# A change to a kernel

A Trainium2 kernel in raw Bass. Each change is traced through the code before it is run; then its result is given, and at the end why.

## The inputs

From the reference program:

~~~python
kernel_name = 'mk_xattn_seq_d1_seqx_r2_fdf5a8'
~~~

The reference program's inputs, by name, type and shape:

~~~text
x: float32 [2, 2048, 512]
ctx_1024: float32 [2, 77, 512]
mask_BxSxS2_bk0: bool [2, 2048, 77]
L0_xattn_qn_w: float32 [512]
L0_xattn_qn_b: float32 [512]
L0_xattn_cn_w: float32 [512]
L0_xattn_cn_b: float32 [512]
L0_xattn_n2_w: float32 [512]
L0_xattn_n2_b: float32 [512]
L0_xattn_q_w: float32 [512, 512]
L0_xattn_kv_w: float32 [512, 1024]
L0_xattn_proj_w: float32 [512, 512]
L0_xattn_proj_b: float32 [512]
L0_xattn_fc1_w: float32 [512, 2048]
L0_xattn_fc1_b: float32 [2048]
L0_xattn_fc2_w: float32 [2048, 512]
L0_xattn_fc2_b: float32 [512]
~~~

## The kernel

This version passes the check below. Parts that the changes do not touch are left out, as marked.

~~~python
import concourse.bass as bass
from concourse import mybir
F32 = mybir.dt.float32
F32R = mybir.dt.float32r
U8 = mybir.dt.uint8
ALU = mybir.AluOpType
ACT = mybir.ActivationFunctionType
AX = mybir.AxisListType
P = 128
EPS = 1e-5
FLT_MAX = 3.4028234663852886e38
HI, LO = 0, 1
PRODUCTS = ((HI, HI), (LO, HI), (HI, LO))
class Unit:
    def __init__(self, q, u):
        self.q, self.u = q, u
    def plus(self, d):
        return Unit(self.q + (self.u + d) // 2, (self.u + d) % 2)
    def slot(self):
        return (self.q % 2) * 2 + self.u
class Count:
    def __init__(self, nc, name, per, start=0):
        self.sem, self.per, self.start = nc.alloc_semaphore(name), per, start
    def after(self, unit, i):
        return unit.q * (2 * self.per) + (unit.u * self.per + self.start + i + 1)
    def wait(self, eng, unit, i):
        value = self.after(unit, i)
        if isinstance(value, int) and value <= self.start:
            return
        eng.wait_ge(self.sem, value)
def build_block(nc, x, ctx, mask, qn_w, qn_b, cn_w, cn_b, n2_w, n2_b, q_w, kv_w, proj_w, proj_b,
                fc1_w, fc1_b, fc2_w, fc2_b, out):
    B, N, C = x.shape
    M = ctx.shape[1]
    HID = fc1_w.shape[1]
    H = 16
    D = C // H
    SCALE = D ** -0.5
    KT = C // P
    HG = P // D
    GM = HG * M
    UT = 2
    UN = UT * P
    NU = B * N // UN
    NC = -(-GM // P)
    CH0 = [c * (GM - P) // (NC - 1) for c in range(NC)]
    CH0[-1] = GM - P
    SB = 512
    ST = SB // P
    NS = B * N // SB
    JT = HID // P
    assert B == 2 and N % UN == 0 and NU % 2 == 0 and NU >= 8 and NS % 2 == 0 and NS >= 4
    x_v = x.rearrange("b (n t p) c -> b p n t c", t=UT, p=P)
    mask_v = mask.rearrange("b (n t p) m -> b p n t m", t=UT, p=P)
    x2_dram = nc.dram_tensor("x2_scratch", [B * N, C], F32, kind="Internal").ap()
    x2_units = x2_dram.rearrange("(b n t p) c -> b p n t c", b=B, t=UT, p=P)
# ... lines 57 to 62 left out
    def at(name, shape, dt, offset=None):
        size = 1 if dt is U8 else 4
        for s in shape[1:]:
            size *= s
        if offset is None:
            offset = top[0]
            top[0] += (size + 31) // 32 * 32
        return nc.alloc_sbuf_tensor_at(name, shape, dt, offset=offset)
    ident = at("ident", [P, P], F32)
    cols = at("cols", [P, 40], F32)
    qbias = at("qbias", [P, KT], F32)
    mhalf = at("mhalf", [P, 4], F32)
    wscale = at("wscale", [P, KT], F32)
    region1 = top[0]
    wq = [at(f"wq{s}", [P, KT, C], F32R) for s in "hl"]
    kbd = [at(f"kbd{s}", [P, B, KT, GM], F32R) for s in "hl"]
    xT = [at(f"xT{s}", [P, KT, UN], F32R) for s in "hl"]
    qT = [at(f"qT{s}", [P, KT, UN], F32R) for s in "hl"]
    xhat = at("xhat", [P, UT, C], F32)
    wp = [at(f"wp{s}", [P, KT, C], F32R) for s in "hl"]
    vbd = [at(f"vbd{s}", [P, B, KT * NC, P], F32R) for s in "hl"]
    S = at("S", [P, 2, UT, H * M], F32)
    PT = [at(f"PT{s}", [P, 2, NC, UN], F32R) for s in "hl"]
    aT = [at(f"aT{s}", [P, KT, UN], F32R) for s in "hl"]
    xr = at("xr", [P, 4, UT, C], F32)
    projb = at("projb", [P, C], F32)
    mask_in = at("mask_in", [P, 2, UT, M], U8)
    negm = at("negm", [P, 2, UT, M], F32)
    bnst = at("bnst", [P, UT, 6], F32)
    mv = at("mv", [P, UT, 2], F32)
    veps = at("veps", [P, UT], F32)
    rstd = at("rstd", [P, UT], F32)
    region2 = top[0]
    kvw = at("kvw", [P, KT, 2 * C], F32)
    qraw = at("qraw", [P, KT, C], F32)
    praw = at("praw", [P, KT, C], F32)
    cx = at("cx", [P, B, C], F32)
    cxT = at("cxT", [P, KT, B, M], F32)
    vtok = [at(f"vtok{s}", [P, B, C], F32R) for s in "hl"]
    rows = at("rows", [40, P], F32)
    cbn = at("cbn", [P, B, 6], F32)
    cmv = at("cmv", [P, B, 2], F32)
    cve = at("cve", [P, B], F32)
    crs = at("crs", [P, B], F32)
    end0 = top[0]
    top[0] = region2
    x2_0 = at("x2_0", [P, ST, C], F32)
    hT_0 = [at(f"hT0{s}", [P, KT, SB], F32R) for s in "hl"]
    w1raw = at("w1raw", [P, 2, KT, P], F32)
    w2raw = at("w2raw", [P, 2, C], F32)
    hhat = at("hhat", [P, C], F32)
    fc2b = at("fc2b", [P, C], F32)
    gT_start = top[0]
    gT = [at(f"gT{s}", [P, 4, SB], F32R) for s in "hl"]
    gT_end = top[0]
    hbn = at("hbn", [P, 6], F32)
    hmv = at("hmv", [P, 2], F32)
    hve = at("hve", [P, 1], F32)
    hrs = at("hrs", [P, 1], F32)
    end2 = top[0]
    top[0] = max(end0, gT_start)
    nmax = at("nmax", [P, 2, UT, H], F32)
    esum = at("esum", [P, 2, UT, H], F32)
    rsum = at("rsum", [P, 2, UT, H], F32)
    assert top[0] <= gT_end, (top[0], gT_start, gT_end, end0)
    top[0] = region1
    w1 = at("w1", [P, JT, 2, KT, P], F32R)
    w2 = at("w2", [P, JT, 2, C], F32R)
    x2_1 = at("x2_1", [P, ST, C], F32)
    hT_1 = [at(f"hT1{s}", [P, KT, SB], F32R) for s in "hl"]
    g = at("g", [P, SB], F32)
    assert top[0] <= region2 and max(end0, end2) <= 229344, (top[0], region2, end0, end2)
    x2 = [x2_0, x2_1]
    hT = [hT_0, hT_1]
    QNW, QNB, CNW, CNB, N2W, N2B, F1B = (4 * i for i in range(7))
    bank = [nc.alloc_psum_tensor(f"bank{i}", [P, 512], F32) for i in range(8)]
    bA, bS, bT, bV = bank[0:2], bank[2:4], bank[4:6], bank[6:8]
    bC, bF, bX = [bank[i] for i in (2, 3, 6, 7)], bank[0:2], bank[4]
    def sem(name):
        return nc.alloc_semaphore(name)
    d_rows, d_ctx, d_kw, d_vw, d_qw, d_pw, d_projb = (sem(f"d_{n}") for n in
                                                      ("rows", "ctx", "kw", "vw", "qw", "pw", "projb"))
    d_vbd = [sem("d_vbd0"), sem("d_vbd1")]
    d_x = [sem("d_x0"), sem("d_x1")]
    d_mask = [sem("d_mask0"), sem("d_mask1")]
    d_x2st = sem("d_x2st")
    p_ident, p_half, p_zero, p_crs = (sem(f"p_{n}") for n in ("ident", "half", "zero", "crs"))
    t_cols, v_cols, v_cve, v_ctx, t_ctxT, v_ctxT = (sem(n) for n in
                                                    ("t_cols", "v_cols", "v_cve", "v_ctx", "t_ctxT", "v_ctxT"))
    t_keys, a_keys, v_keys, t_vals, a_vals, v_vals = (sem(n) for n in
                                                      ("t_keys", "a_keys", "v_keys", "t_vals", "a_vals", "v_vals"))
    t_qbias, v_qbias, v_wscale, a_wq, v_wq, a_wp, v_wp = (sem(n) for n in ("t_qbias", "v_qbias", "v_wscale", "a_wq",
                                                                           "v_wq", "a_wp", "v_wp"))
    def count(name, per, start=0):
        return Count(nc, name, per, start)
    t_scores = count("t_scores", UT * KT)
    v_scores = count("v_scores", UT * KT, 2)
    v_max = count("v_max", UT)
    a_exp = count("a_exp", UT)
    v_rsum = count("v_rsum", UT)
    p_prob = count("p_prob", UT)
    t_probT = count("t_probT", KT * UT, 1)
    a_probT = count("a_probT", KT * UT)
    v_probT = count("v_probT", KT * UT, 2)
    t_av = count("t_av", KT, 2)
    a_av = count("a_av", KT)
    v_av = count("v_av", KT)
    t_proj = count("t_proj", UT, 1)
    v_res = count("v_res", UT, 2)
    t_xT = count("t_xT", UT)
    a_xT = count("a_xT", UT)
    v_xT = count("v_xT", UT)
    t_q = count("t_q", UT, 1)
    a_q = count("a_q", UT)
# ... lines 177 to 181 left out
    p_neg = count("p_neg", 1)
    counts1 = [v_scores, t_probT, v_probT, t_av, t_proj, v_res, t_q, v_q]
    d_w1 = [sem("d_w1_0"), sem("d_w1_1")]
    d_w2 = [sem("d_w2_0"), sem("d_w2_1")]
# ... lines 186 to 193 left out
    v_ghi = count("v_ghi", JT)
# ... lines 195 to 198 left out
    def f32(ap):
        return ap.bitcast(F32)
    def units(lo, hi, eng, body):
        with eng.Fori(lo // 2, hi // 2) as q:
            for u in range(2):
                body(Unit(q, u))
    def static(n):
        return Unit(n // 2, n % 2)
    LOOP = (0, NU - 6)
    NORM2 = {NU - 6 + t: t for t in range(ST)}
    SPLIT = {NU - 2: (0, 1), NU - 1: (2, 3)}
    W1_AHEAD = 4
    def pipeline(eng, step):
        step(static(-3), norm=True)
        step(static(-2), front=True, norm=True, prep="q")
        step(static(-1), scores=True, front=True, norm=True, prep="scores")
        units(*LOOP, eng, lambda k: step(k, back=True, scores=True, front=True, norm=True))
        for n in range(LOOP[1], NU):
            step(static(n), back=True, scores=n + 1 < NU, front=n + 2 < NU, norm=n + 3 < NU,
                 norm2=NORM2.get(n), split=SPLIT.get(n, ()))
    NORMS = [5 + 2 * t for t in range(ST)]
    assert NORMS[-1] + 2 < JT
    def blocks(eng, step):
        step(static(0), first=True)
        with eng.Fori(0, (NS - 2) // 2) as i:
            step(Unit(i, 1))
            step(Unit(i + 1, 0))
        step(static(NS - 1), last=True)
    last_unit = static(NU - 1)
    a_ctxT = sem("a_ctxT")
    s_chain = sem("v_chain")
    v_zero = sem("v_zero")
    p_less = count("p_less", 1)
    v_esum = count("v_esum", 1)
    def h_bank(n, t):
        return bA[0] if isinstance(n.q, int) and n.q == 0 and n.u == 0 else bX
    def load_row(eng, i):
        v = (qn_w, qn_b, cn_w, cn_b, n2_w, n2_b, fc1_b)[i]
        eng.dma_start(rows[4 * i:4 * i + v.shape[0] // P, :], v.rearrange("(k p) -> k p", p=P)).then_inc(d_rows, 16)
    def sync_program(sp):
        def load_x(n):
            sp.dma_start(xr[:, bass.ds(n.slot(), 1), :, :],
                         x_v[n.u][:, bass.ds(n.q, 1), :, :]).then_inc(d_x[n.u], 16)
        def load_mask(n):
            sp.dma_start(mask_in[:, n.u:n.u + 1, :, :],
                         mask_v[n.u][:, bass.ds(n.q, 1), :, :]).then_inc(d_mask[n.u], 16)
# ... lines 245 to 251 left out
        sp.wait_ge(d_x[0], 16)
        load_x(static(1))
        load_x(static(2))
        sp.wait_ge(d_x[1], 16)
        load_x(static(3))
        for n in (2, 3):
            p_neg.wait(sp, static(n - 2), 0)
            load_mask(static(n))
        sp.wait_ge(p_zero, 2)
        for b, part, h, c in ((b, part, h, c) for b in range(B) for part in (HI, LO) for h in range(HG) for c in range(NC)):
            if (part, h, c) == (HI, 0, 0):
                sp.wait_ge(v_vals, b + 1)
            own = 0 if c == 0 else CH0[c - 1] + P
            r0, r1 = max(h * M, own), min((h + 1) * M, CH0[c] + P)
            if r0 < r1:
                sp.dma_start(
                    f32(vbd[part][r0 - CH0[c]:r1 - CH0[c], b, :, :]).rearrange("p (g c) n -> p g c n", c=NC)[
                        :, :, c, h * D:(h + 1) * D],
                    f32(vtok[part][r0 - h * M:r1 - h * M, b, :]).rearrange("p (g n) -> p g n", g=KT)[
                        :, :, h * D:(h + 1) * D]).then_inc(d_vbd[b], 16)
        def step(k, more=True):
            v_res.wait(sp, k, UT - 1)
            sp.dma_start(x2_units[k.u][:, bass.ds(k.q, 1), :, :],
                         xr[:, bass.ds(k.slot(), 1), :, :]).then_inc(d_x2st, 16)
            if more:
                sp.wait_ge(d_x2st, k.q * 32 + (k.u * 16 + 16))
                load_x(k.plus(4))
                load_mask(k.plus(4))
        units(0, NU - 8, sp, step)
        def load_w1(j):
            if j >= 2:
                sp.wait_ge(v_w1, j - 1)
            sp.dma_start(w1raw[:, j % 2, :, :], fc1_v[j]).then_inc(d_w1[j % 2], 16)
        def load_w2(j):
            if j >= 2:
                sp.wait_ge(v_w2, j - 1)
            sp.dma_start(w2raw[:, j % 2, :], fc2_v[j]).then_inc(d_w2[j % 2], 16)
        def load_x2(s):
            sp.dma_start(x2[s.u][:, :, :].unsqueeze(1),
                         x2_blocks[:, bass.ds(s.q * 2 + s.u, 1), :, :]).then_inc(d_x2[s.u], 16)
        def store_out(s):
            v_out.wait(sp, s, ST - 1)
            sp.dma_start(out_blocks[:, bass.ds(s.q * 2 + s.u, 1), :, :],
                         x2[s.u][:, :, :].unsqueeze(1)).then_inc(d_out, 16)
            sp.wait_ge(d_out, s.q * 32 + (s.u * 16 + 16))
# ... lines 297 to 306 left out
        t_proj.wait(sp, last_unit, UT - 1)
        sp.wait_ge(d_x2st, 16 * NU)
        load_x2(static(1))
        for j in range(2, JT):
# ... lines 311 to 326 left out
    def gpsimd_program(pool):
        pool.memset(mhalf[:, :], -0.5).then_inc(p_half, 1)
        pool.memset(ident[:, :], 0.0).then_inc(p_ident, 1)
        pool.wait_ge(p_ident, 1)
        pool.affine_select(out=ident[:, :], in_=ident[:, :], compare_op=ALU.not_equal, fill=1.0, base=0,
                           pattern=[[-1, P]], channel_multiplier=1).then_inc(p_ident, 1)
        pool.wait_ge(p_half, 1)
        def power(dst, src, n):
            return pool.tensor_tensor(dst, src, mhalf[0:n, 0:src.shape[1]], ALU.pow)
        pool.wait_ge(v_cve, 1)
        power(crs[0:M, :], cve[0:M, :], M).then_inc(p_crs, 1)
        for t in vbd:
            pool.memset(f32(t[:, :, :, :]).rearrange("p a b c -> p (a b c)"), 0.0).then_inc(p_zero, 1)
        def may_negate(n):
            pool.wait_ge(d_mask[n.u], n.q * 16 + 16)
            v_scores.wait(pool, n.plus(-2), UT * KT - 1)
        def negative(n):
            pool.tensor_scalar(negm[:, n.u, :, :], mask_in[:, n.u, :, :], -FLT_MAX, 1.0, ALU.mult,
                               ALU.mult).then_inc(p_neg.sem, 1)
        def step(k, back=False, scores=False, front=False, norm=False, prep=None,
                 norm2=None, split=()):
            def add_projb(t):
                v = xr[:, bass.ds(k.slot(), 1), t, :]
                pool.tensor_tensor(v, v, projb[:, :].unsqueeze(1), ALU.add).then_inc(p_projb.sem, 1)
            if front:
                may_negate(k.plus(2))
            if back:
                add_projb(0)
            if front:
                negative(k.plus(2))
            if back:
                add_projb(1)
            if norm2 is not None:
                h_rstd(static(0), norm2)
            if scores:
                n = k.plus(1)
                v_max.wait(pool, n, 1)
                v = S[:, n.u, 1, :].rearrange("p (h m) -> p h m", h=H)
                pool.tensor_tensor(v, v, nmax[:, n.u, 1, :].unsqueeze(2).to_broadcast([P, H, M]),
                                   ALU.add).then_inc(p_less.sem, 1)
            if norm2 is not None:
                h_bias(static(0), norm2)
            if norm:
                n = k.plus(3)
                v_veps.wait(pool, n, 0)
                v_xhat.wait(pool, n.plus(-1), UT - 1)
                power(rstd[:, :], veps[:, :], P).then_inc(p_rstd.sem, 1)
            if scores:
                n = k.plus(1)
                for t in range(UT):
                    v_rsum.wait(pool, n, t)
                    v = S[:, n.u, t, :].rearrange("p (h m) -> p h m", h=H)
                    pool.tensor_tensor(v, v, rsum[:, n.u, t, :].unsqueeze(2).to_broadcast([P, H, M]),
                                       ALU.mult).then_inc(p_prob.sem, 1)
            if prep == "scores":
                pool.wait_ge(d_projb, 16)
        def h_rstd(n, t):
            v_hve.wait(pool, n, t)
            power(hrs[:, :], hve[:, :], P).then_inc(p_hrs.sem, 1)
        def h_bias(n, t):
            if isinstance(n.q, int) and n.q == 0 and n.u == 0 and t == 0:
                pool.wait_ge(d_fc2b, 16)
            v_hhat.wait(pool, n, t)
            v = x2[n.u][:, t, :]
            pool.tensor_tensor(v, v, fc2b[:, :], ALU.add).then_inc(p_fc2b.sem, 1)
        pipeline(pool, step)
        def step2(s, first=False, last=False):
            for j in range(JT):
                if not last and j in NORMS:
                    h_rstd(s.plus(1), NORMS.index(j))
                    h_bias(s.plus(1), NORMS.index(j))
        blocks(pool, step2)
    def scalar_program(act):
# ... lines 400 to 406 left out
        def keys_hi():
            act.wait_ge(t_keys, 1)
            act.wait_ge(v_zero, 2)
            for h2 in range(2):
                for h in range(HG):
                    r = slice(h * D, (h + 1) * D)
                    i = act.activation(kbd[HI][r, :, 2 * h2:2 * h2 + 2, h * M:(h + 1) * M].rearrange("p b g m -> p g b m"),
                                       bank[4 + h2][r, 0:4 * M].rearrange("p (g b m) -> p g b m", g=2, b=B), ACT.Copy)
            i.then_inc(a_keys, 1)
        def values_hi(b):
            act.wait_ge(t_vals, b + 1)
            act.activation(vtok[HI][0:M, b, :], bank[6 + b][0:M, :], ACT.Copy).then_inc(a_vals, 1)
        act.wait_ge(v_cols, 1)
        act.wait_ge(t_ctxT, 1)
        for k in range(KT):
            i = act.activation(cxT[:, k, 1, :], bank[3][:, k * M:(k + 1) * M], ACT.Identity,
                               bias=cols[:, CNB + k:CNB + k + 1], scale=cols[:, CNW + k:CNW + k + 1])
        i.then_inc(a_ctxT, 1)
        act.wait_ge(v_wscale, 1)
        act.wait_ge(d_qw, 16)
        for k in range(KT):
            act.activation(wq[HI][:, k, :], qraw[:, k, :], ACT.Copy, scale=wscale[:, k:k + 1]).then_inc(a_wq, 1)
        def step(k, back=False, scores=False, front=False, norm=False, prep=None,
                 norm2=None, split=()):
            b, s, f = k, k.plus(1), k.plus(2)
            def x_hi(t):
                t_xT.wait(act, f, t)
                t_q.wait(act, f.plus(-1), UT - 1)
                act.activation(xT[HI][:, :, t * P:(t + 1) * P], bA[t][:, :].rearrange("p (k n) -> p k n", k=KT),
                               ACT.Copy).then_inc(a_xT.sem, 1)
            def q_hi(h):
                t_q.wait(act, f, h)
                for m in (2 * h, 2 * h + 1):
                    i = act.activation(qT[HI][:, m, :], bA[h][:, (m % 2) * UN:(m % 2 + 1) * UN], ACT.Identity,
                                       bias=qbias[:, m:m + 1])
                i.then_inc(a_q.sem, 1)
            def prob_hi(g_):
                for t in range(UT):
                    i = g_ * UT + t
                    if t == 0:
                        t_av.wait(act, b, g_ - 2)
                    t_probT.wait(act, b, i)
                    act.activation(PT[HI][:, g_ % 2, :, t * P:(t + 1) * P],
                                   bT[i % 2][:, 0:NC * P].rearrange("p (c n) -> p c n", c=NC),
                                   ACT.Copy).then_inc(a_probT.sem, 1)
            def av_hi(g_):
                if g_ == 0:
                    t_proj.wait(act, b.plus(-1), UT - 1)
                t_av.wait(act, b, g_)
                act.activation(aT[HI][:, g_, :], bV[g_ % 2][:, 0:UN], ACT.Copy).then_inc(a_av.sem, 1)
            def exps(t, lo, hi):
                if lo == 0:
                    v_max.wait(act, s, t)
                for h in range(lo, hi):
                    v = S[:, s.u, t, h * M:(h + 1) * M]
                    i = act.activation(v, v, ACT.Exp, bias=nmax[:, s.u, t, h:h + 1],
                                       accum_out=esum[:, s.u, t, h:h + 1])
                if hi == H:
                    i.then_inc(a_exp.sem, 1)
            def exp_all(t):
                p_less.wait(act, s, 0)
                v = S[:, s.u, t, :]
                act.activation(v, v, ACT.Exp).then_inc(a_exp.sem, 1)
# ... lines 470 to 472 left out
            if prep == "q":
                keys_hi()
                act.wait_ge(d_pw, 16)
                act.activation(wp[HI][:, :, :], praw[:, :, :], ACT.Copy).then_inc(a_wp, 1)
            if split:
                w1_hi(split[0])
# ... lines 479 to 522 left out
        def w1_hi(j):
            act.wait_ge(d_w1[j % 2], 16 * (j // 2) + 16)
            if j == 0:
                t_q.wait(act, last_unit, UT - 1)
            if j == W1_AHEAD:
                t_proj.wait(act, last_unit, UT - 1)
            act.activation(w1[:, j, HI, :, :], w1raw[:, j % 2, :, :], ACT.Copy).then_inc(a_w1, 1)
        def w2_hi(j):
            act.wait_ge(d_w2[j % 2], 16 * (j // 2) + 16)
            if j == 0:
                t_proj.wait(act, last_unit, UT - 1)
            act.activation(w2[:, j, HI, :], w2raw[:, j % 2, :], ACT.Copy).then_inc(a_w2, 1)
        def h_hi(n, t):
            t_hT.wait(act, n, t)
            for k in range(KT):
                v = h_bank(n, t)[:, k * P:(k + 1) * P]
                i = act.activation(v, v, ACT.Identity,
                                   bias=cols[:, N2B + k:N2B + k + 1], scale=cols[:, N2W + k:N2W + k + 1])
            i.then_inc(a_hy.sem, 1)
            a_hy.wait(act, n, t)
            act.activation(hT[n.u][HI][:, :, t * P:(t + 1) * P],
                           h_bank(n, t)[:, :].rearrange("p (k n) -> p k n", k=KT), ACT.Copy).then_inc(a_hT.sem, 1)
        pipeline(act, step)
        def step2(s, first=False, last=False):
            if first:
                p_projb.wait(act, last_unit, UT - 1)
# ... lines 549 to 560 left out
    def vector_program(dve):
        for c in counts1:
            dve.sem_inc(c.sem, c.start)
        def zero_keys(part):
            dve.memset(f32(kbd[part][:, :, :, :]).rearrange("p a b c -> p (a b c)"), 0.0).then_inc(v_zero, 1)
        zero_keys(HI)
        dve.wait_ge(d_ctx, 16)
# ... lines 568 to 581 left out
        dve.wait_ge(t_cols, 1)
        dve.tensor_copy(cols[:, :], bank[7][:, 0:40]).then_inc(v_cols, 1)
        dve.wait_ge(v_cols, 1)
        dve.tensor_scalar(wscale[:, :], cols[:, QNW:QNW + KT], SCALE, None, ALU.mult).then_inc(v_wscale, 1)
# ... lines 586 to 591 left out
        def q_weights():
            dve.wait_ge(v_wscale, 1)
            for k in range(KT):
                dve.wait_ge(a_wq, k + 1)
                i = dve.scalar_tensor_tensor(out=wq[LO][:, k, :], in0=qraw[:, k, :], scalar=wscale[:, k:k + 1],
                                             in1=f32(wq[HI][:, k, :]), op0=ALU.mult, op1=ALU.subtract)
            i.then_inc(v_wq, 1)
        def q_bias():
            dve.wait_ge(t_qbias, 1)
            dve.tensor_scalar(qbias[:, :], bank[2][:, 0:KT], SCALE, None, ALU.mult).then_inc(v_qbias, 1)
        def keys_lo():
            dve.wait_ge(a_keys, 1)
            for h2 in range(2):
                for h in range(HG):
                    r = slice(h * D, (h + 1) * D)
                    i = dve.tensor_tensor(*(kbd[part][r, :, 2 * h2:2 * h2 + 2, h * M:(h + 1) * M].rearrange(
                        "p b g m -> p g b m") if part == LO else
                        bank[4 + h2][r, 0:4 * M].rearrange("p (g b m) -> p g b m", g=2, b=B) for part in (LO, HI)),
                        f32(kbd[HI][r, :, 2 * h2:2 * h2 + 2, h * M:(h + 1) * M]).rearrange("p b g m -> p g b m"),
                        ALU.subtract)
            i.then_inc(v_keys, 1)
        def values_lo(b):
            dve.wait_ge(a_vals, b + 1)
            dve.tensor_tensor(vtok[LO][0:M, b, :], bank[6 + b][0:M, :], f32(vtok[HI][0:M, b, :]),
                              ALU.subtract).then_inc(v_vals, 1)
        def proj_weights():
            dve.wait_ge(a_wp, 1)
            dve.tensor_tensor(wp[LO][:, :, :], praw[:, :, :], f32(wp[HI][:, :, :]), ALU.subtract).then_inc(v_wp, 1)
        def step(k, back=False, scores=False, front=False, norm=False, prep=None,
                 norm2=None, split=()):
            b, s, f, n = k, k.plus(1), k.plus(2), k.plus(3)
            def masked(t, g_):
                i = t * KT + g_
                if i == 0:
                    p_neg.wait(dve, s, 0)
                    t_probT.wait(dve, s.plus(-2), KT * UT - 1)
                t_scores.wait(dve, s, i)
                dve.tensor_tensor(S[:, s.u, t, g_ * GM:(g_ + 1) * GM].rearrange("p (h m) -> p h m", h=HG),
                                  bS[i % 2][:, 0:GM].rearrange("p (h m) -> p h m", h=HG),
                                  negm[:, s.u, t, :].unsqueeze(1).to_broadcast([P, HG, M]),
                                  ALU.add).then_inc(v_scores.sem, 1)
            def maximum(t):
                v_scores.wait(dve, s, (t + 1) * KT - 1)
                dve.tensor_reduce(nmax[:, s.u, t, :], S[:, s.u, t, :].rearrange("p (h m) -> p h m", h=H), AX.X,
                                  ALU.max, negate=True).then_inc(v_max.sem, 1)
            def x_lo(t):
                a_xT.wait(dve, f, t)
                v = slice(t * P, (t + 1) * P)
                dve.tensor_tensor(xT[LO][:, :, v], bA[t][:, :].rearrange("p (k n) -> p k n", k=KT),
                                  f32(xT[HI][:, :, v]), ALU.subtract).then_inc(v_xT.sem, 1)
            def q_lo(h):
                a_q.wait(dve, f, h)
                for m in (2 * h, 2 * h + 1):
                    i = dve.scalar_tensor_tensor(out=qT[LO][:, m, :], in0=bA[h][:, (m % 2) * UN:(m % 2 + 1) * UN],
                                                 scalar=qbias[:, m:m + 1], in1=f32(qT[HI][:, m, :]),
                                                 op0=ALU.add, op1=ALU.subtract)
                i.then_inc(v_q.sem, 1)
            def prob_lo(g_, tiles=range(UT)):
                for t in tiles:
                    i = g_ * UT + t
                    v = slice(t * P, (t + 1) * P)
                    a_probT.wait(dve, b, i)
                    dve.tensor_tensor(PT[LO][:, g_ % 2, :, v],
                                      bT[i % 2][:, 0:NC * P].rearrange("p (c n) -> p c n", c=NC),
                                      f32(PT[HI][:, g_ % 2, :, v]), ALU.subtract).then_inc(v_probT.sem, 1)
            def av_lo(g_):
                a_av.wait(dve, b, g_)
                dve.tensor_tensor(aT[LO][:, g_, :], bV[g_ % 2][:, 0:UN], f32(aT[HI][:, g_, :]),
                                  ALU.subtract).then_inc(v_av.sem, 1)
            def exp_sum():
                a_exp.wait(dve, s, 1)
                dve.tensor_reduce(esum[:, s.u, 1, :], S[:, s.u, 1, :].rearrange("p (h m) -> p h m", h=H), AX.X,
                                  ALU.add).then_inc(v_esum.sem, 1)
            def recip(t):
                if t == 1:
                    v_esum.wait(dve, s, 0)
                else:
                    a_exp.wait(dve, s, 0)
                dve.reciprocal(rsum[:, s.u, t, :], esum[:, s.u, t, :]).then_inc(v_rsum.sem, 1)
            def stats():
                dve.wait_ge(d_x[n.u], n.q * 16 + 16)
                for t in range(UT):
                    dve.bn_stats(bnst[:, t, :], xr[:, bass.ds(n.slot(), 1), t, :]).then_inc(v_bn.sem, 1)
            def variance():
                for t in range(UT):
                    dve.bn_aggr(mv[:, t, :], bnst[:, t, :]).then_inc(v_mv.sem, 1)
                v_mv.wait(dve, n, UT - 1)
                dve.tensor_scalar(veps[:, :], mv[:, :, 1], EPS, None, ALU.add).then_inc(v_veps.sem, 1)
            def normed():
                p_rstd.wait(dve, n, 0)
                for t in range(UT):
                    t_xT.wait(dve, n.plus(-1), t)
                    dve.tensor_scalar(xhat[:, t:t + 1, :], xr[:, bass.ds(n.slot(), 1), t, :], mv[:, t, 0:1],
                                      rstd[:, t:t + 1], ALU.subtract, ALU.mult).then_inc(v_xhat.sem, 1)
            def residual(t):
                t_proj.wait(dve, b, t)
                p_projb.wait(dve, b, t)
                v = xr[:, bass.ds(b.slot(), 1), t, :]
                dve.tensor_tensor(v, bV[t][:, :].unsqueeze(1), v, ALU.add).then_inc(v_res.sem, 1)
            if prep == "q":
                q_weights()
# ... lines 693 to 782 left out
        def w1_lo(j):
            dve.wait_ge(a_w1, j + 1)
            dve.tensor_tensor(w1[:, j, LO, :, :], w1raw[:, j % 2, :, :], f32(w1[:, j, HI, :, :]),
                              ALU.subtract).then_inc(v_w1, 1)
        def w2_lo(j):
            dve.wait_ge(a_w2, j + 1)
            dve.tensor_tensor(w2[:, j, LO, :], w2raw[:, j % 2, :], f32(w2[:, j, HI, :]),
                              ALU.subtract).then_inc(v_w2, 1)
        def h_stats(n, t):
            if t == 0:
                dve.wait_ge(d_x2[n.u], n.q * 16 + 16)
            dve.bn_stats(hbn[:, :], x2[n.u][:, t, :]).then_inc(v_hbn.sem, 1)
        def h_variance(n, t):
            dve.bn_aggr(hmv[:, :], hbn[:, :]).then_inc(v_hmv.sem, 1)
            v_hmv.wait(dve, n, t)
            dve.tensor_scalar(hve[:, :], hmv[:, 1:2], EPS, None, ALU.add).then_inc(v_hve.sem, 1)
        def h_normed(n, t):
            p_hrs.wait(dve, n, t)
            t_hT.wait(dve, n, t - 1)
            dve.tensor_scalar(hhat[:, :], x2[n.u][:, t, :], hmv[:, 0:1], hrs[:, 0:1], ALU.subtract,
                              ALU.mult).then_inc(v_hhat.sem, 1)
        def h_norm(n, t):
            h_stats(n, t)
            v_hbn.wait(dve, n, t)
            h_variance(n, t)
            h_normed(n, t)
        def h_lo(n, t):
            a_hT.wait(dve, n, t)
            v = slice(t * P, (t + 1) * P)
            dve.tensor_tensor(hT[n.u][LO][:, :, v], h_bank(n, t)[:, :].rearrange("p (k n) -> p k n", k=KT), f32(hT[n.u][HI][:, :, v]), ALU.subtract).then_inc(v_hT.sem, 1)
        pipeline(dve, step)
        def step2(s, first=False, last=False):
            def output(n, t):
                t_fc2.wait(dve, n, (JT - 1) * ST + t)
                p_fc2b.wait(dve, n, t)
                dve.tensor_tensor(x2[n.u][:, t, :], bC[t][:, :], x2[n.u][:, t, :], ALU.add).then_inc(v_out.sem, 1)
            for j in range(JT):
                a_gelu.wait(dve, s, j)
                t_fc2.wait(dve, s, (j - 3) * ST - 1)
                dve.tensor_copy(gT[HI][:, j % 4, :], g[:, :]).then_inc(v_ghi.sem, 1)
                norming = not last and j in NORMS
                if norming:
                    h_stats(s.plus(1), NORMS.index(j))
                    v_hbn.wait(dve, s.plus(1), NORMS.index(j))
                v_ghi.wait(dve, s, j)
                dve.tensor_tensor(gT[LO][:, j % 4, :], g[:, :], f32(gT[HI][:, j % 4, :]),
                                  ALU.subtract).then_inc(v_glo.sem, 1)
                if first:
                    w2_lo(j)
                if first and j + W1_AHEAD < JT:
                    w1_lo(j + W1_AHEAD)
                if not first and j == 1:
                    for t in range(ST):
                        output(s.plus(-1), t)
                if not last and j - 2 in NORMS:
                    h_lo(s.plus(1), NORMS.index(j - 2))
                if norming:
# ... lines 840 to 845 left out
    def tensor_program(pe):
# ... lines 847 to 852 left out
        pe.wait_ge(d_rows, 16 * 7)
        pe.transpose(bank[7][:, 0:40], rows[:, :], ident[0:40, 0:40]).then_inc(t_cols, 1)
        def q_bias():
            pe.wait_ge(v_cols, 1)
            pe.wait_ge(d_qw, 16)
            for m in range(KT):
                for k in range(KT):
                    i = pe.matmul(bank[2][:, m:m + 1], qraw[:, k, m * P:(m + 1) * P], cols[:, QNB + k:QNB + k + 1],
                                  start=(k == 0), stop=(k == KT - 1))
            i.then_inc(t_qbias, 1)
        def keys():
            pe.wait_ge(v_ctxT, 1)
            pe.wait_ge(a_ctxT, 1)
            pe.wait_ge(d_kw, 16)
            for g_ in range(KT):
                for k in range(KT):
                    i = pe.matmul(bank[4 + g_ // 2][:, (g_ % 2) * B * M:(g_ % 2 + 1) * B * M],
                                  kvw[:, k, g_ * P:(g_ + 1) * P], cxT[:, k, :, :].rearrange("p b m -> p (b m)"),
                                  start=(k == 0), stop=(k == KT - 1))
            i.then_inc(t_keys, 1)
        def values(b):
            pe.wait_ge(d_vw, 16)
            for k in range(KT):
                i = pe.matmul(bank[6 + b][0:M, :], cxT[:, k, b, :], kvw[:, k, C:2 * C],
                              start=(k == 0), stop=(k == KT - 1))
            i.then_inc(t_vals, 1)
        def step(k, back=False, scores=False, front=False, norm=False, prep=None,
                 norm2=None, split=()):
            b, s, f = k, k.plus(1), k.plus(2)
            def score(t, g_):
                i = t * KT + g_
                if i == 0:
                    v_q.wait(pe, s, UT - 1)
                v_scores.wait(pe, s, i - 2)
                for n, (w, d) in enumerate(PRODUCTS):
                    mm = pe.matmul(bS[i % 2][:, 0:GM], qT[d][:, g_, t * P:(t + 1) * P], kbd[w][:, s.u, g_, :],
                                   start=(n == 0), stop=(n == 2))
                mm.then_inc(t_scores.sem, 1)
            def x_T(t):
                v_xhat.wait(pe, f, t)
                v_q.wait(pe, f.plus(-1), t)
                if t == 0 and norm2:
                    v_hT.wait(pe, static(0), norm2 - 1)
                for c in range(KT):
                    mm = pe.transpose(bA[t][:, c * P:(c + 1) * P], xhat[:, t, c * P:(c + 1) * P], ident[:, :])
                mm.then_inc(t_xT.sem, 1)
            def q(m):
                if m == 0:
                    v_xT.wait(pe, f, UT - 1)
                n = 0
                for c in range(KT):
                    for w, d in PRODUCTS:
                        mm = pe.matmul(bA[m // 2][:, (m % 2) * UN:(m % 2 + 1) * UN], wq[w][:, c, m * P:(m + 1) * P],
                                       xT[d][:, c, :], start=(n == 0), stop=(n == 3 * KT - 1))
                        n += 1
                if m % 2:
                    mm.then_inc(t_q.sem, 1)
            def prob_T1(g_, t):
                i = g_ * UT + t
                if i == 0:
                    p_prob.wait(pe, b, UT - 1)
                v_probT.wait(pe, b, i - 2)
                for c in range(NC):
                    r = g_ * GM + CH0[c]
                    mm = pe.transpose(bT[i % 2][:, c * P:(c + 1) * P], S[:, b.u, t, r:r + P], ident[:, :])
                mm.then_inc(t_probT.sem, 1)
            def prob_T(g_):
                for t in range(UT):
                    prob_T1(g_, t)
            def av(g_):
                if g_ == 0:
                    pe.wait_ge(d_vbd[b.u], 16 * 12)
                v_probT.wait(pe, b, g_ * UT + UT - 1)
                if g_ < 2:
                    v_res.wait(pe, b.plus(-1), g_)
                else:
                    v_av.wait(pe, b, g_ - 2)
                n = 0
                for c in range(NC):
                    for w, d in PRODUCTS:
                        mm = pe.matmul(bV[g_ % 2][:, 0:UN], vbd[w][:, b.u, g_ * NC + c, :], PT[d][:, g_ % 2, c, :],
                                       start=(n == 0), stop=(n == 3 * NC - 1))
                        n += 1
                mm.then_inc(t_av.sem, 1)
            def proj(t):
                n = 0
                for c in range(KT):
                    if t == 0 and c in (0, KT - 1):
                        v_av.wait(pe, b, KT - 2 + (c > 0))
                    for w, d in PRODUCTS:
                        mm = pe.matmul(bV[t][:, :], aT[d][:, c, t * P:(t + 1) * P], wp[w][:, c, :],
                                       start=(n == 0), stop=(n == 3 * KT - 1))
                        n += 1
                mm.then_inc(t_proj.sem, 1)
            if prep == "q":
                keys()
# ... lines 949 to 1014 left out
            if back:
                proj(0)
                proj(1)
        def fc1(s, j, first=False, parts=range(KT)):
            if first:
                pe.wait_ge(v_w1, j + 1)
# ... lines 1021 to 1030 left out
            if parts[-1] == KT - 1:
                mm.then_inc(t_fc1.sem, 1)
        def h_T(n, t):
            v_hhat.wait(pe, n, t)
            if h_bank(n, t) is bX:
                v_hT.wait(pe, n, t - 1)
            else:
                v_q.wait(pe, static(NU - 4 + t), 0)
            for c in range(KT):
                mm = pe.transpose(h_bank(n, t)[:, c * P:(c + 1) * P], hhat[:, c * P:(c + 1) * P], ident[:, :])
            mm.then_inc(t_hT.sem, 1)
        pipeline(pe, step)
        def step2(s, first=False, last=False):
            def fc2(n, j):
                if first:
                    pe.wait_ge(v_w2, j + 1)
                v_glo.wait(pe, n, j)
                for t in range(ST):
                    if first and j == 0 and t == 0:
                        v_res.wait(pe, last_unit, UT - 1)
                    if j == 0:
                        v_out.wait(pe, n.plus(-1), t)
                    for i, (w, d) in enumerate(PRODUCTS):
                        mm = pe.matmul(bC[t][:, :], gT[d][:, j % 4, t * P:(t + 1) * P], w2[:, j, w, :],
                                       start=(j == 0 and i == 0), stop=(j == JT - 1 and i == 2))
                    mm.then_inc(t_fc2.sem, 1)
            for j in range(JT):
                if not first or j >= 2:
                    fc1(s, j, first)
                if j >= 2:
                    fc2(s, j - 2)
                elif not first:
                    fc2(s.plus(-1), JT - 2 + j)
                if not last and j - 1 in NORMS:
                    h_T(s.plus(1), NORMS.index(j - 1))
            if first:
                pe.wait_ge(v_w2, JT)
            if last:
# ... lines 1069 to 1077 left out
INPUTS = ["x", "ctx_1024", "mask_BxSxS2_bk0"] + [
    f"L0_xattn_{n}" for n in ("qn_w", "qn_b", "cn_w", "cn_b", "n2_w", "n2_b", "q_w", "kv_w", "proj_w", "proj_b",
                              "fc1_w", "fc1_b", "fc2_w", "fc2_b")]
def kernel(**inputs):
# ... lines 1082 to 1086 left out
    for name in INPUTS:
        a = np.ascontiguousarray(inputs[name])
        arrays[f"in_{name}"] = a
        args.append(nc.dram_tensor(f"in_{name}", a.shape, mybir.dt.from_np(a.dtype), kind="ExternalInput").ap())
    args.append(nc.dram_tensor("out_0", inputs["x"].shape, F32, kind="ExternalOutput").ap())
# ... lines 1092 to 1094 left out
~~~

## The check

Each version is built for the chip and then run in the instruction-level simulator with its race detector on. The run must end, and the outputs must be finite and agree with the reference within bounds. A version can fail by a data race, a semaphore race, a deadlock, NaN or inf, wrong values, a read of memory that it has not written, or a refusal by the build. The simulator fills memory that was never written with NaN and refuses most reads of bytes that still belong to an earlier tile. The race detector takes semaphore waits and drains, with what follows from them, as order. Queue order serves between TensorE's matmuls and transposes, except in the row-tile case below; on another engine it does not order a compute instruction's write after an earlier compute instruction's read, whatever the distance. It also counts as data races, when nothing orders them, two engines on one PSUM bank and 32-partition quadrant, reads included; two matmuls from different row tiles of one tiling mode into one bank and quadrant; and two Pool instructions in which different Q7 cores both read or both write the same 16 partitions, the cores being counted from each operand's start partition. A wait on an engine's compute instruction covers its earlier compute instructions. Most reads of SBUF or PSUM bytes last written under another tensor's name are refused, padding included.

## Change 1, to the kernel above

~~~diff
--- before.py
+++ after.py
@@ -42,9 +42,12 @@
     UT = 2
     UN = UT * P
     NU = B * N // UN
-    NC = -(-GM // P)
-    CH0 = [c * (GM - P) // (NC - 1) for c in range(NC)]
-    CH0[-1] = GM - P
+    START = [min(i * P, 2 * GM - P) for i in range(-(-2 * GM // P))]
+    CHUNKS = [[i for i, r in enumerate(START) if r < GM], [i for i, r in enumerate(START) if r + P > GM]]
+    NEW = [CHUNKS[0], [i for i in CHUNKS[1] if i not in CHUNKS[0]]]
+    NC = len(CHUNKS[0])
+    NP = 2 * NC + len(NEW[1])
+    assert len(CHUNKS[1]) == NC and NEW[1] == list(range(NC, len(START))) and KT == 4
     SB = 512
     ST = SB // P
     NS = B * N // SB
@@ -80,9 +83,9 @@
     qT = [at(f"qT{s}", [P, KT, UN], F32R) for s in "hl"]
     xhat = at("xhat", [P, UT, C], F32)
     wp = [at(f"wp{s}", [P, KT, C], F32R) for s in "hl"]
-    vbd = [at(f"vbd{s}", [P, B, KT * NC, P], F32R) for s in "hl"]
+    vbd = at("vbd", [P, B, 2, KT * NC, P], F32R)
     S = at("S", [P, 2, UT, H * M], F32)
-    PT = [at(f"PT{s}", [P, 2, NC, UN], F32R) for s in "hl"]
+    PT = [at(f"PT{s}", [P, NP, UN], F32R) for s in "hl"]
     aT = [at(f"aT{s}", [P, KT, UN], F32R) for s in "hl"]
     xr = at("xr", [P, 4, UT, C], F32)
     projb = at("projb", [P, C], F32)
@@ -98,7 +101,7 @@
     praw = at("praw", [P, KT, C], F32)
     cx = at("cx", [P, B, C], F32)
     cxT = at("cxT", [P, KT, B, M], F32)
-    vtok = [at(f"vtok{s}", [P, B, C], F32R) for s in "hl"]
+    vtok = at("vtok", [P, B, 2, C], F32R)
     rows = at("rows", [40, P], F32)
     cbn = at("cbn", [P, B, 6], F32)
     cmv = at("cmv", [P, B, 2], F32)
@@ -113,7 +116,7 @@
     hhat = at("hhat", [P, C], F32)
     fc2b = at("fc2b", [P, C], F32)
     gT_start = top[0]
-    gT = [at(f"gT{s}", [P, 4, SB], F32R) for s in "hl"]
+    gT = [[at(f"gT{s}{i}", [P, SB], F32R) for i in range(4 if s == "h" else 2)] for s in "hl"]
     gT_end = top[0]
     hbn = at("hbn", [P, 6], F32)
     hmv = at("hmv", [P, 2], F32)
@@ -131,6 +134,7 @@
     x2_1 = at("x2_1", [P, ST, C], F32)
     hT_1 = [at(f"hT1{s}", [P, KT, SB], F32R) for s in "hl"]
     g = at("g", [P, SB], F32)
+    gT[LO] += [at(f"gTl{i}", [P, SB], F32R) for i in range(2, 4)]
     assert top[0] <= region2 and max(end0, end2) <= 229344, (top[0], region2, end0, end2)
     x2 = [x2_0, x2_1]
     hT = [hT_0, hT_1]
@@ -164,7 +168,7 @@
     t_probT = count("t_probT", KT * UT, 1)
     a_probT = count("a_probT", KT * UT)
     v_probT = count("v_probT", KT * UT, 2)
-    t_av = count("t_av", KT, 2)
+    t_av = count("t_av", KT, 1)
     a_av = count("a_av", KT)
     v_av = count("v_av", KT)
     t_proj = count("t_proj", UT, 1)
@@ -224,6 +228,12 @@
             step(Unit(i, 1))
             step(Unit(i + 1, 0))
         step(static(NS - 1), last=True)
+    def slot(g_, i):
+        return (g_ // 2 * len(START) + i) % NP
+    def new_slots(g_):
+        i, n = slot(g_, NEW[g_ % 2][0]), len(NEW[g_ % 2])
+        assert i + n <= NP
+        return slice(i, i + n), n
     last_unit = static(NU - 1)
     a_ctxT = sem("a_ctxT")
     s_chain = sem("v_chain")
@@ -258,17 +268,18 @@
             p_neg.wait(sp, static(n - 2), 0)
             load_mask(static(n))
         sp.wait_ge(p_zero, 2)
-        for b, part, h, c in ((b, part, h, c) for b in range(B) for part in (HI, LO) for h in range(HG) for c in range(NC)):
-            if (part, h, c) == (HI, 0, 0):
-                sp.wait_ge(v_vals, b + 1)
-            own = 0 if c == 0 else CH0[c - 1] + P
-            r0, r1 = max(h * M, own), min((h + 1) * M, CH0[c] + P)
-            if r0 < r1:
-                sp.dma_start(
-                    f32(vbd[part][r0 - CH0[c]:r1 - CH0[c], b, :, :]).rearrange("p (g c) n -> p g c n", c=NC)[
-                        :, :, c, h * D:(h + 1) * D],
-                    f32(vtok[part][r0 - h * M:r1 - h * M, b, :]).rearrange("p (g n) -> p g n", g=KT)[
-                        :, :, h * D:(h + 1) * D]).then_inc(d_vbd[b], 16)
+        for b in range(B):
+            sp.wait_ge(v_vals, b + 1)
+            for odd, n, h in ((odd, n, h) for odd in range(2) for n in range(NC) for h in range(HG)):
+                i, row0 = CHUNKS[odd][n], odd * GM + h * M
+                own = 0 if i == 0 else START[i - 1] + P
+                r0, r1 = max(row0, own), min(row0 + M, START[i] + P)
+                if r0 < r1:
+                    sp.dma_start(
+                        f32(vbd[r0 - START[i]:r1 - START[i], b, :, :, :]).rearrange(
+                            "p t (a o c) n -> p (t a) o c n", o=2, c=NC)[:, :, odd, n, h * D:(h + 1) * D],
+                        f32(vtok[r0 - row0:r1 - row0, b, :, :]).rearrange(
+                            "p t (a o n) -> p (t a) o n", o=2, n=P)[:, :, odd, h * D:(h + 1) * D]).then_inc(d_vbd[b], 16)
         def step(k, more=True):
             v_res.wait(sp, k, UT - 1)
             sp.dma_start(x2_units[k.u][:, bass.ds(k.q, 1), :, :],
@@ -335,8 +346,8 @@
             return pool.tensor_tensor(dst, src, mhalf[0:n, 0:src.shape[1]], ALU.pow)
         pool.wait_ge(v_cve, 1)
         power(crs[0:M, :], cve[0:M, :], M).then_inc(p_crs, 1)
-        for t in vbd:
-            pool.memset(f32(t[:, :, :, :]).rearrange("p a b c -> p (a b c)"), 0.0).then_inc(p_zero, 1)
+        for b in range(B):
+            pool.memset(f32(vbd[:, b, :, :, :]).rearrange("p a b c -> p (a b c)"), 0.0).then_inc(p_zero, 1)
         def may_negate(n):
             pool.wait_ge(d_mask[n.u], n.q * 16 + 16)
             v_scores.wait(pool, n.plus(-2), UT * KT - 1)
@@ -415,7 +426,7 @@
             i.then_inc(a_keys, 1)
         def values_hi(b):
             act.wait_ge(t_vals, b + 1)
-            act.activation(vtok[HI][0:M, b, :], bank[6 + b][0:M, :], ACT.Copy).then_inc(a_vals, 1)
+            act.activation(vtok[0:M, b, HI, :], bank[6 + b][0:M, :], ACT.Copy).then_inc(a_vals, 1)
         act.wait_ge(v_cols, 1)
         act.wait_ge(t_ctxT, 1)
         for k in range(KT):
@@ -443,11 +454,14 @@
             def prob_hi(g_):
                 for t in range(UT):
                     i = g_ * UT + t
-                    if t == 0:
-                        t_av.wait(act, b, g_ - 2)
+                    if i == 0:
+                        t_av.wait(act, b.plus(-1), KT - 1)
+                    if i == (KT - 1) * UT:
+                        t_av.wait(act, b, 0)
                     t_probT.wait(act, b, i)
-                    act.activation(PT[HI][:, g_ % 2, :, t * P:(t + 1) * P],
-                                   bT[i % 2][:, 0:NC * P].rearrange("p (c n) -> p c n", c=NC),
+                    slots, n = new_slots(g_)
+                    act.activation(PT[HI][:, slots, t * P:(t + 1) * P],
+                                   bT[i % 2][:, 0:n * P].rearrange("p (c n) -> p c n", c=n),
                                    ACT.Copy).then_inc(a_probT.sem, 1)
             def av_hi(g_):
                 if g_ == 0:
@@ -612,7 +626,7 @@
             i.then_inc(v_keys, 1)
         def values_lo(b):
             dve.wait_ge(a_vals, b + 1)
-            dve.tensor_tensor(vtok[LO][0:M, b, :], bank[6 + b][0:M, :], f32(vtok[HI][0:M, b, :]),
+            dve.tensor_tensor(vtok[0:M, b, LO, :], bank[6 + b][0:M, :], f32(vtok[0:M, b, HI, :]),
                               ALU.subtract).then_inc(v_vals, 1)
         def proj_weights():
             dve.wait_ge(a_wp, 1)
@@ -651,9 +665,9 @@
                     i = g_ * UT + t
                     v = slice(t * P, (t + 1) * P)
                     a_probT.wait(dve, b, i)
-                    dve.tensor_tensor(PT[LO][:, g_ % 2, :, v],
-                                      bT[i % 2][:, 0:NC * P].rearrange("p (c n) -> p c n", c=NC),
-                                      f32(PT[HI][:, g_ % 2, :, v]), ALU.subtract).then_inc(v_probT.sem, 1)
+                    slots, n = new_slots(g_)
+                    dve.tensor_tensor(PT[LO][:, slots, v], bT[i % 2][:, 0:n * P].rearrange("p (c n) -> p c n", c=n),
+                                      f32(PT[HI][:, slots, v]), ALU.subtract).then_inc(v_probT.sem, 1)
             def av_lo(g_):
                 a_av.wait(dve, b, g_)
                 dve.tensor_tensor(aT[LO][:, g_, :], bV[g_ % 2][:, 0:UN], f32(aT[HI][:, g_, :]),
@@ -819,13 +833,13 @@
             for j in range(JT):
                 a_gelu.wait(dve, s, j)
                 t_fc2.wait(dve, s, (j - 3) * ST - 1)
-                dve.tensor_copy(gT[HI][:, j % 4, :], g[:, :]).then_inc(v_ghi.sem, 1)
+                dve.tensor_copy(gT[HI][j % 4][:, :], g[:, :]).then_inc(v_ghi.sem, 1)
                 norming = not last and j in NORMS
                 if norming:
                     h_stats(s.plus(1), NORMS.index(j))
                     v_hbn.wait(dve, s.plus(1), NORMS.index(j))
                 v_ghi.wait(dve, s, j)
-                dve.tensor_tensor(gT[LO][:, j % 4, :], g[:, :], f32(gT[HI][:, j % 4, :]),
+                dve.tensor_tensor(gT[LO][j % 4][:, :], g[:, :], f32(gT[HI][j % 4][:, :]),
                                   ALU.subtract).then_inc(v_glo.sem, 1)
                 if first:
                     w2_lo(j)
@@ -912,9 +926,9 @@
                 if i == 0:
                     p_prob.wait(pe, b, UT - 1)
                 v_probT.wait(pe, b, i - 2)
-                for c in range(NC):
-                    r = g_ * GM + CH0[c]
-                    mm = pe.transpose(bT[i % 2][:, c * P:(c + 1) * P], S[:, b.u, t, r:r + P], ident[:, :])
+                for n, c in enumerate(NEW[g_ % 2]):
+                    r = g_ // 2 * 2 * GM + START[c]
+                    mm = pe.transpose(bT[i % 2][:, n * P:(n + 1) * P], S[:, b.u, t, r:r + P], ident[:, :])
                 mm.then_inc(t_probT.sem, 1)
             def prob_T(g_):
                 for t in range(UT):
@@ -928,9 +942,9 @@
                 else:
                     v_av.wait(pe, b, g_ - 2)
                 n = 0
-                for c in range(NC):
+                for c, i in enumerate(CHUNKS[g_ % 2]):
                     for w, d in PRODUCTS:
-                        mm = pe.matmul(bV[g_ % 2][:, 0:UN], vbd[w][:, b.u, g_ * NC + c, :], PT[d][:, g_ % 2, c, :],
+                        mm = pe.matmul(bV[g_ % 2][:, 0:UN], vbd[:, b.u, w, g_ * NC + c, :], PT[d][:, slot(g_, i), :],
                                        start=(n == 0), stop=(n == 3 * NC - 1))
                         n += 1
                 mm.then_inc(t_av.sem, 1)
@@ -1051,7 +1065,7 @@
                     if j == 0:
                         v_out.wait(pe, n.plus(-1), t)
                     for i, (w, d) in enumerate(PRODUCTS):
-                        mm = pe.matmul(bC[t][:, :], gT[d][:, j % 4, t * P:(t + 1) * P], w2[:, j, w, :],
+                        mm = pe.matmul(bC[t][:, :], gT[d][j % 4][:, t * P:(t + 1) * P], w2[:, j, w, :],
                                        start=(j == 0 and i == 0), stop=(j == JT - 1 and i == 2))
                     mm.then_inc(t_fc2.sem, 1)
             for j in range(JT):
~~~

### Trace

1. Hunks in order.
- Constants: `CH0` goes; `START`, `CHUNKS`, `NEW`, `NP` come; `NC` becomes `len(CHUNKS[0])`.
- `vbd` and `vtok` become single tensors with a HI/LO axis; `PT` grows to `NP` slots.
- `gT` becomes eight tensors, with `gTl2` and `gTl3` placed after `g` in region1.
- `t_av` starts at 1; `slot` and `new_slots` appear.
- The SP `vbd` DMAs and the Pool memsets are reshaped.
- `prob_hi` gets new `t_av` waits; `prob_lo`, `prob_T1`, `av`, `values_*`, the `gT` writers and `fc2` are re-indexed.

2. Dimensions. Four transposes of 128 columns fill `bA[t]`, so C=512, KT=4, D=32, HG=4. With HID=4C, JT=16. `d_vbd` waits for 12 DMAs, hence 6 pieces per part and NC=3. M=77 gives GM=308, old pieces 0-77, 77-128, 128-154, 154-218, 218-231, 231-308: six. M=77 is tested against the space asserts in step 6.

3. Chunks. 2·GM=616, START=[0,128,256,384,488], CHUNKS=[[0,1,2],[2,3,4]], NEW=[[0,1,2],[3,4]], NP=8; the assert holds. Does the DMA count still reach 12? Even group: 0-77, 77-128, 128-154, 154-231, 231-256, 256-308. Odd group: 308-384, 384-385, 385-462, 462-512, 512-539, 539-616. Each DMA carries both parts, so the total is 12 and `16 * 12` is met exactly. In the destination, t steps 12·128 elements and a steps 6·128 with count 2, so `(t a)` merges; in `vtok`, 512 and 256 merge too. Partitions come from dim 0 alone, as the Trainium skill's SBUF page requires. Rows owned by another chunk or group (488-512 in chunk 4, the far side of chunk 2) stay zero from the memsets, and `p_zero` ≥ 2 covers both batches.

4. Slots. g0 writes 0-2, g1 3-4, g2 5-7, g3 0-1. `av` reads 0,1,2; 2,3,4; 5,6,7; 7,0,1. Can g3 overwrite slots that `av(0)` still reads? `if i == (KT - 1) * UT: t_av.wait(act, b, 0)` closes that. At i=0, `t_av.wait(act, b.plus(-1), KT - 1)` covers the previous unit. DVE's LO write follows through `a_probT`. S columns end at 616+488+128=1232=H·M, and `bT` uses at most 384 columns.

5. `t_av` start. For q=0, u=0 the wait value is -8+4+1+3+1=1, which `dve.sem_inc` supplies. PE's first `t_av` increment depends on `prob_hi` behind that wait, so it cannot meet it instead. Could the stronger first wait deadlock? `av_hi(3)` of unit k sits in ACT's step k, since `b = k`, and already waits for the same count. No cycle arises.

6. Space, in bytes from region2: kvw, qraw and praw 32768, cx 36864, cxT 39328, vtok 47520, rows 48032, small tiles 48192 = end0. `gT_start`=36864, and six tiles give `gT_end`=49152. The nmax trio ends at 48960, fitting by 192. From region1: wq 16384, kbd 36096, xT 44288, qT 52480, xhat 56576, wp 72960, vbd 97536, S 117248, PT 133632 (was 129536), aT 141824, xr 158208, projb 160256, mask_in 160576, negm 161824, the rest 161984 = region2. The overlay is w1 65536, w2 131072, x2_1 139264, hT_1 155648, g 157696, gTl2 159744, gTl3 161792, which fits by 192. In the old layout 157696 against 157888 also leaves 192, so M=76 would fail. M=77 agrees. The total end is unchanged: region2 rises 4096 and end2 falls 4096.

7. PT's growth moved aT, xr, projb, mask_in and negm up by 4096, while the overlay kept its addresses. What does each overlay tile now cover?
- w2 covers the tail of wp, all of vbd and S, and part of PT; `w2_hi(0)` waits `t_proj` of the last unit.
- x2_1 covers PT's tail and aT; SP waits that `t_proj` and `d_x2st` 16·NU.
- hT_1 covers aT's tail and xr; its first write needs x2_1 loaded, so all stores are done.
- g at 155648-157696 formerly covered projb (154112-156160), mask_in and negm. Now xr slot 3 is 154112-158208, and g lies wholly inside it.

8. Who last uses xr slot 3? NS is even and NU=2·NS, so NU/2 is even; unit NU-1 has q=NU/2-1 odd and u=1, hence slot 3. Pool adds projb there, DVE's `residual(0)` and `residual(1)` read and write it after `t_proj`, then the SP store reads it after `v_res`.

9. What orders ACT's first write of g? The printed waits are `p_projb.wait(act, last_unit, UT - 1)` and `p_neg.wait(act, last_unit, 0)`. The first releases projb, the old neighbour, and says the Pool add is done. Neither says anything of the residual or of the DRAM store. GELU 0 also needs fc1 of j=0, and `if not first or j >= 2: fc1(s, j, first)` shows that j=0 and 1 were issued earlier, inside the pipeline, on banks 0 and 1. Those depend on hT_0 and w1, not on the last residual. So GELU 0 can write g while `residual` or the store still uses slot 3: ACT against DVE, and ACT against a DMA read.

10. Could another ACT wait close it? `w1_hi(W1_AHEAD)` waits `t_proj` of the last unit, which precedes the residual. Its `d_w1` wait might carry SP's `d_x2st` wait if load 4 is issued after it and if `w1_hi(4)` precedes GELU 0. Those lines of `sync_program` and ACT's `step2` are partly left out. DVE's printed order waits `a_gelu`, then does `w2_lo(j)` and `w1_lo(j + W1_AHEAD)`, so nothing printed puts weight splitting ahead of GELU.

11. Remaining places. gTl2 touches the last 512 bytes of slot 3 and projb; gTl3 touches projb, mask_in and negm. Both are written at j=2 and 3, behind `w1_lo(4)`, and are probably later than the store. hbn now starts at 49152, beyond nmax's 48960. The list indexing of `gT` agrees in the writers and in `fc2`.

12. Forecast. Chunk arithmetic, slots, counts and space hold. The foremost fault is the relocated xr slot 3 under g: the printed ACT waits still guard the old neighbours, while the last residual and store of unit NU-1 are unordered with GELU 0. A data race is expected; doubt remains only over the unseen ACT lines.

Verdict before the run: it fails with a data race (chance of passing: 27 in 100).

### Result

The version read memory that it had not written, or went out of bounds.

~~~text
RuntimeError: Attempt to read data for sbuf tensor xr_71 (id: 28) accessed memory that's potentially conflicting with
  - g_115 (line 73, 
~~~

## Trying a fix

Steps 8 and 9 found it. The message's `xr_71` is the tile whose slot 3 step 7 places under `g_115`. A late read by `residual` or by the last store meets GELU output. ACT needs `d_x2st` at `16 * NU` first. The message is cut after `g_115`.

~~~diff
--- before.py
+++ after.py
@@ -561,4 +561,5 @@
             if first:
                 p_projb.wait(act, last_unit, UT - 1)
+                act.wait_ge(d_x2st, 16 * NU)
                 p_neg.wait(act, last_unit, 0)
             for j in range(JT):
~~~

The full store count follows `v_res` of the last unit, so it orders both the DVE residual and the SP read before `g`, and through `a_gelu` also before gTl2 and gTl3. SP already waits for this count before `load_x2(static(1))`, and the pipeline work it needs precedes ACT's `step2`. A deadlock through left-out loads, or a hidden race in another relocated tile, remains possible but unlikely. Chance of passing: 87 in 100.

The patched version passed the check.

The run confirms that the missing order between the last use of `xr` slot 3 and the first write of `g` was the fault; the patched version was not run on a chip. The added wait cures the fault, and `a_gelu` carries the same wait to `gTl2` and `gTl3`. It gives up GELU 0 overlapping the last residual and store. No part of the change is lost. The run does not tell which of the two reads was refused.

## Why change 1 failed

The check's stated rule decides: "Most reads of SBUF or PSUM bytes last written under another tensor's name are refused, padding included." A wait that frees an overlaid tile must cover the last use of whatever lies below it.

Before the change `g` lay over `projb` (154112–156160), `mask_in` and `negm`. The Pool add is the last use of `projb`, so the wait on `p_projb` suited it.

By the code a chip has the same missing order and could store GELU values into x2; not run.

The trace in hindsight. Steps 7 to 9 reached the cause with the right bytes. Step 12 went wrong in the kind of failure: "A data race is expected". It did not ask which access comes first in the run.

The printed code pointed to the refusal, though the lines that issue fc1 for j=0, GELU 0 and the last store are left out: fc1 for j=0 is issued inside the pipeline, while the residual of unit NU-1 comes after `t_proj`, at the very end, and its store after `v_res`.

Step 11 left `gTl2` and `gTl3` at "probably later than the store". In the failing version no printed line orders DVE's write of `gTl2` after the store's read of slot 3's last 512 bytes. In the patched version it follows ACT's wait through `a_gelu`.

To carry over. When a buffer grows under a fixed overlay, recompute which old tile each overlay tile covers and check that its wait covers that tile's last use. Where the two tiles have different names and the overwrite likely runs before a read of the old tile, expect the refused read, not the race report.
